# A change to a kernel

A Trainium2 kernel in raw Bass. Each change is traced through the code before it is run; then its result is given, and at the end why.

## The inputs

From the reference program:

~~~python
kernel_name = 'mk_cond_seq_d1_seqx_r4_af4df1'
~~~

The reference program's inputs, by name, type and shape:

~~~text
x: float32 [16, 256, 256]
cond_1024: float32 [16, 256]
L0_cond_ln_g: float32 [256]
L0_cond_ln_b: float32 [256]
L0_cond_Wg: float32 [256, 256]
L0_cond_bg: float32 [256]
L0_cond_Wb: float32 [256, 256]
L0_cond_bb: float32 [256]
L0_cond_Wqkv: float32 [768, 256]
L0_cond_bqkv: float32 [768]
L0_cond_Wp: float32 [256, 256]
L0_cond_bp: float32 [256]
L0_cond_W1: float32 [1024, 256]
L0_cond_b1: float32 [1024]
L0_cond_W2: float32 [256, 1024]
L0_cond_b2: float32 [256]
~~~

## The kernel

This version passes the check below. Parts that the changes do not touch are left out, as marked.

~~~python
from contextlib import ExitStack
import concourse.bass as bass
from concourse import mybir
F32 = mybir.dt.float32
F32R = mybir.dt.float32r
F16 = mybir.dt.float16
BF16 = mybir.dt.bfloat16
ALU = mybir.AluOpType
ACT = mybir.ActivationFunctionType
AX = mybir.AxisListType
P = 128
B, N, D, H = 16, 256, 256, 16
HD = D // H
KT = D // P
TT = N // P
HH = H // 2
EPS = 1e-5
MAX_ROW = P - 2
PART_ROW = (0, 4, 1, 5)
VC = 2 * HD
PV_SLOTS = (10, 2)
Q_SLOTS, K_SLOTS, V_SLOTS, P_SLOTS = (0, 1, 3, 4), (4, 5, 5, 6), (7, 7, 8, 8), (12, 13, 14, 15)
S_MT1, S_AH, S_MT0, S_XT = 1, 10, 9, 10
S_QH, S_KH, S_VH = 5, 7, 9
WARM = (10, 4, 4, 4)
V_FIRST = ((4, 5, 6, 6), (9, 10, 11, 12))
X_FIRST = 10
PIECE = 2
NSTK = 8
NX = 6
S_O1, S_O0 = 3, 12
def cond_block(nc, x, condT, vectors, WgT, WbT, WqkvT, WpT, bp, out):
    gb_dram = nc.dram_tensor("gb_rows", (B, 2 * D), F32, kind="Internal").ap()
    with ExitStack() as ctx:
        def sb(name, shape, dt=F32):
            return ctx.enter_context(nc.sbuf_tensor(name, shape, dt))
        def pb(name):
            return ctx.enter_context(nc.psum_tensor(name, [P, 512], F32))
        def sem(name):
            return ctx.enter_context(nc.semaphore(name))
        wqkv = sb("wqkv", [P, KT, 3 * D])
# ... lines 42 to 44 left out
        wp_h = sb("wp_h", [P, KT, D], F32R)
        wp_l = sb("wp_l", [P, KT, D], F32R)
        wg = sb("wg", [P, KT, D])
# ... lines 48 to 55 left out
        ident = sb("ident", [P, P])
# ... lines 57 to 80 left out
        m_l = sb("m_l", [HH * TT, 2, P], F32R)
        p32 = sb("p32", [P, H, KT * N])
        oT = sb("oT", [P, 2, 2 * N])
        rec = sb("rec", [P, TT, HH, 1])
        o_rows = sb("o_rows", [P, 2, N])
        o_sums, att = wg, wqkv[:, :, 0:D]
        aT_h = sb("aT_h", [P, KT, N], F32R)
        aT_l = sb("aT_l", [P, KT, N], F32R)
        gb = sb("gb", [P, 2, 2 * D])
# ... lines 90 to 95 left out
        sa_ps = [pb("sa0"), pb("sa1")]
        pv_ps = [pb("pv0"), pb("pv1")]
        m0, m1 = pb("m0"), pb("m1")
# ... lines 99 to 165 left out
        pv_done = sem("pv_done")
        oT_ready = sem("oT_ready")
        o_in = [sem("o_in0"), sem("o_in1")]
        rec_ready = sem("rec_ready")
        att_ready = sem("att_ready")
        aTh_ready = sem("aTh_ready")
        aTl_ready = sem("aTl_ready")
        proj_done = sem("proj_done")
        h1_ready = sem("h1_ready")
        pvt_done = sem("pvt_done")
        aT1_done = sem("aT1_done")
        aTth_ready = sem("aTth_ready")
        aTtl_ready = sem("aTtl_ready")
        oTt_ready = sem("oTt_ready")
        ot_done = sem("ot_done")
        rect_ready = sem("rect_ready")
# ... lines 182 to 189 left out
        def wait(eng, s, value):
            if value > 0:
                eng.wait_ge(s, value)
        def raw(ap):
            return ap.bitcast(F32)
        def has(a):
            return 0 <= a < B
        def first(a):
            return a == 0
        def half(a):
            return a // 2
        def par(a):
            return a % 2
        def max_sent(a, g):
            return 32 * (half(a) + (1 if g or par(a) else 0)) if a >= 0 else 0
        def xbuf(a):
            return xa[:, a % NX]
        def steps(body, first=-1, last=B - 1):
            for b in range(first, last):
                body(b)
# ... lines 210 to 213 left out
        def _(sp):
# ... lines 215 to 234 left out
                for n in (low, low + 2) if t == 0 else (2 * low, 2 * low + 1):
                    sp.dma_start(raw((qst, kst)[t][PART_ROW[n]:P:P // HD, p, g * HH:(g + 1) * HH, :]),
                                 raw(src)).then_inc(s, 16)
            def send_out(a, g):
                if not has(a):
                    return
                sp.wait_ge(oT_ready, 2 * a + g + 1)
                wait(sp, aTh_ready, 1 * a)
                wait(sp, aTl_ready, 1 * a)
                for n, dst in enumerate((o_rows, o_sums)):
                    sp.dma_start(dst[:, g, :], oT[n:P:2, g, :]).then_inc(o_in[g], 16)
            def stack(a, g):
                if not has(a):
                    return
                for t in range(2):
                    for low in range(2):
                        send(a, g, t, low)
            def step(b):
                if has(b - 1) or has(b) and not first(b):
                    stack(b + 1, 1)
                if has(b + 4) and has(b):
                    wait(sp, xn_ready, 1 * (b + 2) + 1)
                    wait(sp, h1_ready, 1 * (b - 2) + 1)
                    sp.dma_start(xbuf(b + 4), x_t[b + 4]).then_inc(x_in[(b + 4) % 4], 16)
                send_out(b - 1, 1)
                if has(b):
                    stack(b + 2, 0)
                if first(b + 1):
                    for t in range(2):
                        for low in range(2):
                            send(1, 1, t, low)
                if first(b + 1):
                    sp.wait_ge(gbrow_ready, 1)
                    sp.dma_start(gb_dram, gbrow[:]).then_inc(gb_out, 16)
                if has(b - 1):
                    wait(sp, y_ready, 1 * (b - 3) + 1)
                    if first(b - 1):
                        sp.wait_ge(gb_out, 16)
                    sp.dma_start(gb[:, par(b - 1)], gb_dram[b - 1].rearrange("(a n) -> a n", a=1)
                                 .broadcast_to([P, 2 * D])).then_inc(gb_in[par(b - 1)], 16)
                send_out(b, 0)
                if has(b - 2):
                    wait(sp, y_ready, 1 * (b - 2) + 1)
                    sp.dma_start(out_t[b - 2], y[:, par(b - 2)]).then_inc(y_out[par(b - 2)], 16)
# ... lines 279 to 298 left out
        def _(pool):
# ... lines 300 to 303 left out
            def maxima(a, g):
                if not has(a):
                    return
                wait(pool, ml_ready, 2 * a + g + 1)
                p = par(a)
                for r, m in ((0, m_h), (1, m_l)):
                    pool.dma_start(raw(qst[MAX_ROW + r:MAX_ROW + 1 + r, p, g * HH:(g + 1) * HH, :])
                                 .rearrange("a h (t n) -> a (h t) n", t=TT),
                                 raw(m[:, g, :])).then_inc(max_in[g][p], 16)
# ... lines 313 to 319 left out
            def add_bias(a):
                if first(a):
                    pool.wait_ge(bias_ready, 1)
                wait(pool, xn_ready, 1 * a + 1)
                pool.tensor_tensor(xbuf(a), xbuf(a),
                                   bias_b[:].rearrange("p (a n) -> p a n", a=1).broadcast_to([P, TT, D]),
                                   ALU.add).then_inc(xdb_ready, 1)
            def add_beta(a):
                wait(pool, gb_in[par(a)], 16 * (half(a) + 1))
                wait(pool, h1_ready, 1 * a + 1)
                wait(pool, y_ready, 1 * (a - 1) + 1)
                pool.tensor_tensor(h1b[:], h1[:], gb[:, par(a), D:2 * D].rearrange("p (a n) -> p a n", a=1)
                                   .broadcast_to([P, TT, D]), ALU.add).then_inc(h1b_ready, 1)
            def rstd_out(a):
                wait(pool, ln2_step, 4 * a + 3)
                wait(pool, y_ready, 1 * a)
                pool.tensor_tensor(rstd[:, 1], vare[:, 1], minus_half[:, 1], ALU.pow).then_inc(rstd_ready, 1)
            def low_h(a):
                if not has(a):
                    return
                wait(pool, hTh_ready, 1 * a + 1)
                pool.tensor_tensor(hT_l[:, par(a)], hT[:], hT_h[:, par(a)], ALU.subtract).then_inc(hTl_ready, 1)
            def low_att(a):
                wait(pool, aTh_ready, 1 * a + 1)
                pool.tensor_tensor(aT_l[:], o_rows[:], aT_h[:], ALU.subtract).then_inc(aTl_ready, 1)
            def low_full(a, t, ready):
                pool.wait_ge(full_ready, t + 1)
                pool.tensor_tensor(qk_l[:, par(a), t].rearrange("p g n -> p (g n)"), p32[:, H - 2 + t, :],
                                   qk_h[:, par(a), t].rearrange("p g n -> p (g n)"), ALU.subtract).then_inc(ready, 1)
            def step(b):
                for h in range(H):
                    if h == 5 and has(b):
                        one, two = has(b + 3), has(b - 2)
                        if one:
                            wait(pool, v_step, 3 * (b + 3) + 3)
                            wait(pool, xn_ready, 1 * (b + 3))
                        if two:
                            wait(pool, ln2_step, 4 * (b - 2) + 3)
                            wait(pool, y_ready, 1 * (b - 2))
                        which = slice(0 if one else 1, 2 if two else 1)
                        pool.tensor_tensor(rstd[:, which], vare[:, which], minus_half[:, which],
                                           ALU.pow).then_inc(rstd_ready, 1)
                    if first(b + 1) and h == 0:
                        low_full(1, 0, ql_ready)
                        rstd_x(2)
                        norm_x(2)
                    if first(b + 1) and h == 5:
                        low_full(1, 1, kl_ready)
                        pool.wait_ge(wph_ready, 1)
                        pool.tensor_tensor(wp_l[:], wp[:], wp_h[:], ALU.subtract).then_inc(wpl_ready, 1)
                    if h == 3:
                        maxima(b, 1)
                    if h == 10 and has(b - 1):
                        low_att(b - 1)
                    if h == 11 and has(b):
                        maxima(b + 1, 0)
                    if h == 6 and has(b - 2):
                        add_beta(b - 2)
                    if h == 5 and has(b + 3) and has(b):
                        norm_x(b + 3)
                    if h == 0 and has(b - 1):
                        add_bias(b - 1)
                    if h in (13, 14) and b == B - 2:
                        add_bias(b + h - 13)
                    if h == 12:
                        low_h(b + 3)
            def ones_k(p, first_h, last_h):
                for h in range(first_h, last_h, PIECE):
                    o = pool.memset(raw(kst[:, p, h:h + PIECE, :]).rearrange("p h n -> p (h n)"), 1.0)
                return o
# ... lines 390 to 410 left out
            steps(step)
            maxima(B - 1, 1)
            rstd_out(B - 3)
            add_beta(B - 3)
            low_att(B - 2)
            add_beta(B - 2)
            rstd_out(B - 2)
            wait(pool, gb_in[par(B - 1)], 16 * (half(B - 1) + 1))
# ... lines 419 to 423 left out
        def _(act):
# ... lines 425 to 430 left out
            def high_max(a, g, ps):
                wait(act, mT_done, 2 * a + g + 1)
                if a == 1 and g == 0:
                    act.wait_ge(max_first, 32)
                else:
                    wait(act, max_in[g][1 - par(a)], max_sent(a - 1, g))
                nc.scalar.activation(m_h[:, g, :], ps[0:HH * TT, 0:P], ACT.Copy, scale=-1.0).then_inc(mh_ready, 1)
# ... lines 438 to 455 left out
            def high_v(a, ps):
                wait(act, v_done, 1 * a + 1)
                wait(act, pv_done, 2 * (a - 1))
                nc.scalar.activation(v_st[:, par(a), :, :, 0:VC:2],
                                     ps[:].rearrange("p (t h d) -> p t h d", t=TT, h=H),
                                     ACT.Copy).then_inc(v_ready, 1)
            def evict_out(a, g):
                if not has(a):
                    return
                wait(act, pv_done, 2 * a + g + 1)
                wait(act, o_in[g], 32 * a)
                nc.scalar.activation(oT[:, g, :], pv_ps[g][:], ACT.Copy).then_inc(oT_ready, 1)
            def step(b):
                for h in range(H):
                    if h == S_O1:
                        evict_out(b - 1, 1)
# ... lines 472 to 484 left out
                            act.dma_start(raw(qst[MAX_ROW + r:MAX_ROW + 1 + r, 0, 0:HH, :])
                                          .rearrange("a h (t n) -> a (h t) n", t=TT),
                                          raw(m[:, 0, :])).then_inc(max_first, 16)
                    if h == S_AH and has(b - 1):
                        wait(act, att_ready, 2 * (b - 1) + 2)
                        wait(act, proj_done, 1 * (b - 2) + 1)
                        nc.scalar.activation(aT_h[:].rearrange("p k n -> p (k n)"),
                                             o_rows[:].rearrange("p k n -> p (k n)"), ACT.Copy).then_inc(aTh_ready, 1)
                    if h == S_VH and has(b + 1) and has(b - 1):
                        high_v(b + 1, m0)
                    if h == (X_FIRST if first(b + 1) else S_XT) + 1 and has(b + 3):
# ... lines 496 to 574 left out
                nc.scalar.activation(p32[:, h, :], last_st[h % 4][:], ACT.Exp).then_inc(exp_done, 1)
                if h == 1:
                    high_max(B - 1, 1, pv_ps[0])
            act.wait_ge(pvt_done, 1)
            wait(act, o_in[1], 32 * (B - 1))
            nc.scalar.activation(oT[:, 1, 0:N], pv_ps[1][:, 0:N], ACT.Copy).then_inc(oTt_ready, 1)
            act.wait_ge(pvt_done, 2)
            nc.scalar.activation(oT[:, 1, N:2 * N], m0[:, 0:N], ACT.Copy).then_inc(oTt_ready, 1)
            wait(act, att_ready, 2 * B - 1)
            wait(act, proj_done, B - 1)
            nc.scalar.activation(aT_h[:, 0, :], o_rows[:, 0, :], ACT.Copy).then_inc(aTth_ready, 1)
            act.wait_ge(aT1_done, 1)
            nc.scalar.activation(aT_h[:, 1, :], pv_ps[1][:, 0:N], ACT.Copy).then_inc(aTth_ready, 1)
        @block.vector
        def _(dve):
# ... lines 590 to 599 left out
            def low_max(a, g):
                if not has(a):
                    return
                wait(dve, mh_ready, 2 * a + g + 1)
                dve.scalar_tensor_tensor(out=m_l[:, g, :], in0=((pv_ps[1] if first(a) else m1), pv_ps[0])[g][0:HH * TT, 0:P], scalar=-1.0,
                                         in1=m_h[:, g, :], op0=ALU.mult, op1=ALU.subtract).then_inc(ml_ready, 1)
            def normalise(a, g, stage):
                if not has(a):
                    return
                if stage == 0:
                    wait(dve, o_in[g], 32 * (a + 1))
                    dve.reciprocal(o_sums[:, g, :], o_sums[:, g, :]).then_inc(rec_ready, 1)
                if stage == 1:
                    wait(dve, rec_ready, 2 * a + g + 1)
                    dve.tensor_tensor(o_rows[:, g, :], o_rows[:, g, :], o_sums[:, g, :],
                                      ALU.mult).then_inc(att_ready, 1)
            def low_qk(a, t, ps, hi_ready, lo_ready):
                if not has(a):
                    return
                wait(dve, hi_ready, 1 * a + 1)
                if t == 0:
                    wait(dve, stack_in[1][par(a)], 16 * NSTK * half(a))
                    wait(dve, stack_in[0][par(a)], 16 * NSTK * half(a))
                for g in range(KT):
                    o = dve.scalar_tensor_tensor(out=qk_l[:, par(a), t, g, :], in0=ps[:, g * N:(g + 1) * N],
                                                 scalar=vecs[:, 4 + t, g:g + 1], in1=qk_h[:, par(a), t, g, :],
                                                 op0=ALU.add, op1=ALU.subtract)
                o.then_inc(lo_ready, 1)
            def norm1(a, stage):
                if not has(a):
                    return
                if stage == 0:
                    wait(dve, x_in[a % 4], 16 * (a // 4 + 1))
                    for t in range(TT):
                        o = dve.bn_stats(stats[:, t, :], xbuf(a)[:, t, :])
                    o.then_inc(v_step, 1)
                if stage == 1:
                    wait(dve, v_step, 3 * a + 1)
                    wait(dve, xn_ready, 1 * a)
                    dve.memset(pause[:], 0.0)
                    for t in range(TT):
                        o = dve.bn_aggr(mv[:, t, :], stats[:, t, :])
                    o.then_inc(v_step, 1)
                if stage == 2:
                    wait(dve, v_step, 3 * a + 2)
                    dve.tensor_scalar(vare[:, 0], mv[:, :, 1], EPS, None, ALU.add).then_inc(v_step, 1)
                if stage == 3:
                    wait(dve, rstd_ready, 1 * a + 1)
                    wait(dve, xnT_done, 1 * a)
                    for t in range(TT):
                        o = dve.tensor_scalar(xn[:, t, :], xbuf(a)[:, t, :], mv[:, t, 0:1], rstd[:, 0, t:t + 1],
                                              ALU.subtract, ALU.mult)
                    o.then_inc(xn_ready, 1)
# ... lines 653 to 659 left out
            def low_h_direct(a):
                wait(dve, hTh_ready, 1 * a + 1)
                wait(dve, hT_ready, 1 * a + 1)
                dve.tensor_tensor(hT_l[:, par(a)], hT[:], hT_h[:, par(a)], ALU.subtract).then_inc(hTl_ready, 1)
            def residual(a, stage):
                if not has(a):
                    return
                if stage == 0:
                    wait(dve, proj_done, 1 * a + 1)
                    wait(dve, xdb_ready, 1 * a + 1)
                    wait(dve, h1b_ready, 1 * a)
                    dve.tensor_tensor(h1[:].rearrange("p t n -> p (t n)"), m1[:],
                                      xbuf(a).rearrange("p t n -> p (t n)"), ALU.add).then_inc(h1_ready, 1)
                if stage == 1:
                    wait(dve, h1_ready, 1 * a + 1)
                    for t in range(TT):
                        o = dve.bn_stats(stats2[:, t, :], h1[:, t, :])
                    o.then_inc(ln2_step, 1)
                if stage == 2:
                    wait(dve, ln2_step, 4 * a + 1)
                    dve.memset(pause[:], 0.0)
                    for t in range(TT):
                        o = dve.bn_aggr(mv2[:, t, :], stats2[:, t, :])
                    o.then_inc(ln2_step, 1)
                if stage == 3:
                    wait(dve, ln2_step, 4 * a + 2)
                    dve.tensor_scalar(vare[:, 1], mv2[:, :, 1], EPS, None, ALU.add).then_inc(ln2_step, 1)
                if stage == 4:
                    wait(dve, y_out[par(a)], 16 * half(a))
                    wait(dve, gb_in[par(a)], 16 * (half(a) + 1))
                    for t in range(TT):
                        o = dve.scalar_tensor_tensor(out=y[:, par(a), t, :], in0=h1[:, t, :], scalar=mv2[:, t, 0:1],
                                                     in1=gb[:, par(a), 0:D], op0=ALU.subtract, op1=ALU.mult)
                    o.then_inc(ln2_step, 1)
                if stage == 5:
                    wait(dve, ln2_step, 4 * a + 4)
                    wait(dve, rstd_ready, 1 * a + 6)
                    wait(dve, h1b_ready, 1 * a + 1)
                    for t in range(TT):
                        o = dve.scalar_tensor_tensor(out=y[:, par(a), t, :], in0=y[:, par(a), t, :],
                                                     scalar=rstd[:, 1, t:t + 1], in1=h1b[:, t, :],
                                                     op0=ALU.mult, op1=ALU.add)
                    o.then_inc(y_ready, 1)
            def last_out(a, g):
                wait(dve, pv_done, 2 * a + g + 1)
                wait(dve, o_in[g], 32 * a)
                dve.tensor_copy(oT[:, g, :], pv_ps[g][:]).then_inc(oT_ready, 1)
            def last_high_att(a):
                wait(dve, att_ready, 2 * a + 2)
                wait(dve, proj_done, 1 * (a - 1) + 1)
                dve.tensor_copy(aT_h[:], o_rows[:]).then_inc(aTh_ready, 1)
            def low_att_half(k):
                whole = (o_rows[:, 0, :], pv_ps[1][:, 0:N])[k]
                wait(dve, aTth_ready, k + 1)
                dve.tensor_tensor(aT_l[:, k, :], whole, aT_h[:, k, :], ALU.subtract).then_inc(aTtl_ready, 1)
            def normalise_half(c):
                sums = (sa_ps[0], pv_ps[0])[c][:, 0:N].rearrange("p (t h d) -> p t h d", t=TT, h=4)
                wait(dve, ot_done, c + 1)
                dve.reciprocal(rec[:, :, 4 * c:4 * c + 4], sums[:, :, :, 1:2]).then_inc(rect_ready, 1)
                wait(dve, rect_ready, c + 1)
                dve.tensor_tensor(att[:, :, P:2 * P].rearrange("p t (j d c) -> p c t j d", j=4, c=2)[:, c],
                                  sums[:, :, :, 0:VC:2], rec[:, :, 4 * c:4 * c + 4].broadcast_to([P, TT, 4, HD]),
                                  ALU.mult).then_inc(attt_ready, 1)
            def set_up_rows():
                dve.wait_ge(gbrow_done, 1)
                dve.tensor_copy(gbrow[:], pv_ps[0][0:B, :]).then_inc(gbrow_ready, 1)
            def step(b):
                between = {
                    (2, 1): [lambda: low_max(b, 1), lambda: normalise(b - 1, 0, 0)],
                    (3, 0): [lambda: residual(b - 2, 0), lambda: normalise(b - 1, 0, 1), lambda: residual(b - 2, 1)],
                    (4, 0): [lambda: residual(b - 2, 2)],
                    (4, 1): [lambda: residual(b - 2, 3)],
                    (5, 1): [lambda: low_qk(b + 2, 0, m0, qh_ready, ql_ready)],
                    (7, 0): [lambda: normalise(b - 1, 1, 0)],
                    (7, 1): [lambda: low_qk(b + 2, 1, m1, kh_ready, kl_ready)],
                    (8, 0): [lambda: normalise(b - 1, 1, 1)],
                    (9, 1): [lambda: residual(b - 2, 4)],
                    (12, 1): [lambda: norm1(b + 4, 0)],
                    (13, 1): [lambda: norm1(b + 4, 1)],
                    (14, 1): [lambda: norm1(b + 4, 2)],
                    (11, 0): [lambda: low_max(b + 1, 0), lambda: residual(b - 2, 5)],
                }
                if first(b):
                    between[(1, 1)] = between.pop((2, 1))
                if first(b + 1):
                    for slot in ((4, 0), (4, 1), (5, 1), (7, 1), (11, 0)):
                        del between[slot]
                    between[(9, 0)] = [lambda: low_max(0, 0)]
                for h in range(H):
                    for part in between.get((h, 0), []):
                        part()
                    maximum(b + 1, h)
                    for part in between.get((h, 1), []):
                        part()
# ... lines 754 to 795 left out
            steps(step)
            residual(B - 3, 0)
            low_max(B - 1, 1)
            for stage in (1, 2, 3):
                residual(B - 3, stage)
            normalise(B - 2, 0, 0)
            normalise(B - 2, 0, 1)
            last_out(B - 2, 1)
            residual(B - 3, 4)
            normalise(B - 2, 1, 0)
            normalise(B - 2, 1, 1)
            last_high_att(B - 2)
            last_out(B - 1, 0)
            residual(B - 3, 5)
            residual(B - 2, 0)
            for stage in (1, 2, 3):
                residual(B - 2, stage)
            normalise(B - 1, 0, 0)
            normalise(B - 1, 0, 1)
            normalise_half(0)
            normalise_half(1)
            low_att_half(0)
# ... lines 818 to 840 left out
        def _(pe):
            def mm(o, l, r, start, stop):
                return nc.tensor.matmul(o, l, r, start=start, stop=stop)
            def parts(o, l_h, l_l, r_h, r_l, k):
                for n, (l, r) in enumerate(((l_h, r_h), (l_l, r_h), (l_h, r_l))):
                    last = mm(o, l, r, k == 0 and n == 0, k == KT - 1 and n == 2)
                return last
# ... lines 848 to 858 left out
                          wqkv_l[:, k, 2 * D:3 * D], k)
                if quarter == 3:
                    o.then_inc(v_done, 1)
            def project_out(quarter):
                t, k = quarter // KT, quarter % KT
                o = parts(m1[:, t * D:(t + 1) * D], aT_h[:, k, t * P:(t + 1) * P],
                          aT_l[:, k, t * P:(t + 1) * P], wp_h[:, k, :], wp_l[:, k, :], k)
                if quarter == 3:
                    o.then_inc(proj_done, 1)
            def scores_max(a, h):
                if not has(a):
# ... lines 870 to 891 left out
            def weigh(b, g):
                p = par(b)
                wait(pe, exp_done, 16 * b + HH * (g + 1))
                wait(pe, oT_ready, 2 * b + g - 1)
                if g == 0:
                    wait(pe, v_ready, 1 * b + 1)
                    wait(pe, ml_ready, 2 * b + 2)
                if first(b):
                    pe.wait_ge((v_ones_ready, bias_ready)[g], 1)
                for q in range(2):
                    for k in range(TT):
                        for j in range(4):
                            h = HH * g + 4 * q + j
                            o = mm(pv_ps[g][32 * j:32 * j + VC, q * N:(q + 1) * N], v_st[:, p, k, h, :],
                                   p32[:, h, k * N:(k + 1) * N], k == 0, k == TT - 1)
                o.then_inc(pv_done, 1)
            def warm_up(n):
                for _ in range(n):
                    mm(sa_ps[1][:], zeros[:, 0:P], zeros[:], True, True)
            def transpose_max(a, g, ps):
# ... lines 912 to 961 left out
                            o = mm(m0[:, g * N:(g + 1) * N], l[:, k, g * P:(g + 1) * P], r[:, 1, k, :],
                                   n == 0 and g == 0 and k == 0, n == 2 and g == KT - 1 and k == KT - 1)
                o.then_inc(q_done, 1)
            def last_scores(h):
                b, p = B - 1, par(B - 1)
                if h % HH == 0:
                    wait(pe, max_in[h // HH][p], max_sent(b, h // HH))
                if h < 2:
                    wait(pe, exp_done, 16 * b + h - 1)
                elif h < 4:
                    wait(pe, max_done, 16 * b + H + h - 3)
                else:
                    wait(pe, exp_done, 16 * b + h - 3)
                for t in range(TT):
                    o = mm(last_st[h % 4][:, t * N:(t + 1) * N], kst[:, p, h, t * P:(t + 1) * P],
                           qst[:, p, h, :], True, True)
                o.then_inc(st_done, 1)
            def last_weigh(half):
                p, bank = par(B - 1), (pv_ps[1], m0)[half]
                wait(pe, exp_done, 16 * (B - 1) + 12 + 4 * half)
                if half == 0:
                    wait(pe, oT_ready, 2 * (B - 2) + 2)
                else:
                    wait(pe, v_ready, B)
                for k in range(TT):
                    for j in range(4):
                        h = HH + 4 * half + j
                        o = mm(bank[32 * j:32 * j + VC, 0:N], v_st[:, p, k, h, :],
                               p32[:, h, k * N:(k + 1) * N], k == 0, k == TT - 1)
                o.then_inc(pvt_done, 1)
            def last_project(quarters):
                for quarter in quarters:
                    if quarter == 0:
                        wait(pe, aTl_ready, B - 1)
                        wait(pe, h1_ready, B - 2)
                    project_out(quarter)
            def last_step():
                last_scores(0)
                last_scores(1)
# ... lines 1001 to 1004 left out
                weigh(B - 2, 1)
                for h in range(4, 8):
                    last_scores(h)
                for h in range(8, 11):
                    last_scores(h)
                last_scores(11)
                weigh(B - 1, 0)
                for h in range(12, 16):
                    last_scores(h)
                last_project((0, 1, 2, 3))
                last_weigh(0)
                last_weigh(1)
            def project_half(k, into):
                for t in range(TT):
# ... lines 1019 to 1024 left out
                if k == KT - 1 and into == 1:
                    o.then_inc(projb_done, 1)
            def finish():
                wait(pe, oT_ready, 2 * B - 1)
                for c, bank in ((0, sa_ps[0]), (1, pv_ps[0])):
                    pe.wait_ge(oTt_ready, c + 1)
                    for t in range(TT):
# ... lines 1032 to 1051 left out
            def step(b):
                for h in range(H):
# ... lines 1054 to 1093 left out
                    for quarter in [n for n in range(4) if P_SLOTS[n] == h and has(b - 1)]:
                        if quarter == 0 and first(b - 1):
                            pe.wait_ge(wpl_ready, 1)
                        if quarter == 0:
                            wait(pe, aTl_ready, 1 * (b - 1) + 1)
                            wait(pe, h1_ready, 1 * (b - 2) + 1)
                            wait(pe, kl_ready, (1 * (b + 2) + 1) if has(b + 2) else B)
                            wait(pe, ml_ready, 2 * min(b + 1, B - 1) + 1)
                        project_out(quarter)
                    if h < 4 and first(b + 1):
                        if h == 0:
                            pe.wait_ge(kl_ready, 1)
# ... lines 1106 to 1140 left out
def kernel(**inputs):
# ... lines 1142 to 1151 left out
    def by_rows(w):
        return np.moveaxis(w.reshape((2, 2, HH // 2, HD) + w.shape[1:]), 1, 3).reshape(w.shape)
# ... lines 1154 to 1165 left out
    args = [nc.dram_tensor(name, a.shape, mybir.dt.from_np(a.dtype), kind="ExternalInput").ap()
            for name, a in arrays.items()]
    args.append(nc.dram_tensor("out_dram", (B, N, D), F32, kind="ExternalOutput").ap())
# ... lines 1169 to 1172 left out
~~~

## The check

Each version is built for the chip and then run in the instruction-level simulator with its race detector on. The run must end, and the outputs must be finite and agree with the reference within bounds. A version can fail by a data race, a semaphore race, a deadlock, NaN or inf, wrong values, a read of memory that it has not written, or a refusal by the build. The simulator fills memory that was never written with NaN and refuses most reads of bytes that still belong to an earlier tile.

## Change 1, to the kernel above

~~~diff
--- before.py
+++ after.py
@@ -20,7 +20,9 @@
 VC = 2 * HD
 PV_SLOTS = (10, 2)
 Q_SLOTS, K_SLOTS, V_SLOTS, P_SLOTS = (0, 1, 3, 4), (4, 5, 5, 6), (7, 7, 8, 8), (12, 13, 14, 15)
-S_MT1, S_AH, S_MT0, S_XT = 1, 10, 9, 10
+S_MT1, S_MT0, S_XT = 1, 9, 10
+OUT_PRODUCTS = [(l, r, k, t) for k in range(2) for l, r in ((0, 0), (0, 1), (1, 0)) for t in range(2)]
+S_AH, S_LA = (12, 13), 9
 S_QH, S_KH, S_VH = 5, 7, 9
 WARM = (10, 4, 4, 4)
 V_FIRST = ((4, 5, 6, 6), (9, 10, 11, 12))
@@ -30,6 +32,7 @@
 NX = 6
 S_O1, S_O0 = 3, 12
 def cond_block(nc, x, condT, vectors, WgT, WbT, WqkvT, WpT, bp, out):
+    rec_dram = nc.dram_tensor("rec_rows", (2, HH // 2, 2 * N), F32, kind="Internal").ap()
     gb_dram = nc.dram_tensor("gb_rows", (B, 2 * D), F32, kind="Internal").ap()
     with ExitStack() as ctx:
         def sb(name, shape, dt=F32):
@@ -81,9 +84,10 @@
         m_l = sb("m_l", [HH * TT, 2, P], F32R)
         p32 = sb("p32", [P, H, KT * N])
         oT = sb("oT", [P, 2, 2 * N])
-        rec = sb("rec", [P, TT, HH, 1])
+        rec = sb("rec", [P, 2, TT, HH, 1])
         o_rows = sb("o_rows", [P, 2, N])
-        o_sums, att = wg, wqkv[:, :, 0:D]
+        sums = sb("sums", [P, 2, HH * N // P])
+        o_rec, att = wg, wqkv[:, :, 0:D]
         aT_h = sb("aT_h", [P, KT, N], F32R)
         aT_l = sb("aT_l", [P, KT, N], F32R)
         gb = sb("gb", [P, 2, 2 * D])
@@ -166,13 +170,19 @@
         pv_done = sem("pv_done")
         oT_ready = sem("oT_ready")
         o_in = [sem("o_in0"), sem("o_in1")]
+        sums_in = [sem("sums_in0"), sem("sums_in1")]
+        rec_out = [sem("rec_out0"), sem("rec_out1")]
+        rec_in = [sem("rec_in0"), sem("rec_in1")]
+        o_done = sem("o_done")
         rec_ready = sem("rec_ready")
         att_ready = sem("att_ready")
+        attT_done = sem("attT_done")
         aTh_ready = sem("aTh_ready")
         aTl_ready = sem("aTl_ready")
         proj_done = sem("proj_done")
         h1_ready = sem("h1_ready")
         pvt_done = sem("pvt_done")
+        aT0_done = sem("aT0_done")
         aT1_done = sem("aT1_done")
         aTth_ready = sem("aTth_ready")
         aTtl_ready = sem("aTtl_ready")
@@ -235,20 +245,38 @@
                 for n in (low, low + 2) if t == 0 else (2 * low, 2 * low + 1):
                     sp.dma_start(raw((qst, kst)[t][PART_ROW[n]:P:P // HD, p, g * HH:(g + 1) * HH, :]),
                                  raw(src)).then_inc(s, 16)
+            def by_transfer(a, g):
+                return has(a) and 2 * a + g < 2 * B - 3
             def send_out(a, g):
-                if not has(a):
+                if not by_transfer(a, g):
                     return
                 sp.wait_ge(oT_ready, 2 * a + g + 1)
-                wait(sp, aTh_ready, 1 * a)
-                wait(sp, aTl_ready, 1 * a)
-                for n, dst in enumerate((o_rows, o_sums)):
-                    sp.dma_start(dst[:, g, :], oT[n:P:2, g, :]).then_inc(o_in[g], 16)
+                wait(sp, rec_out[g], 16 * a)
+                sp.dma_start(sums[:, g, :], oT[1:P:32, g, :]).then_inc(sums_in[g], 16)
+                wait(sp, aTh_ready, 2 * (a - 1) + g + 1)
+                wait(sp, aTl_ready, 2 * (a - 1) + g + 1)
+                sp.dma_start(o_rows[:, g, :], oT[0:P:2, g, :]).then_inc(o_in[g], 16)
+            def store_rec(a, g):
+                if not by_transfer(a, g):
+                    return
+                sp.wait_ge(rec_ready, 2 * a + g + 1)
+                sp.dma_start(rec_dram[g], sums[:, g, :]).then_inc(rec_out[g], 16)
+            def spread_rec(a, g):
+                if not by_transfer(a, g):
+                    return
+                sp.wait_ge(rec_out[g], 16 * (a + 1))
+                wait(sp, att_ready, 2 * (a - 1) + g + 1)
+                for c in range(2):
+                    sp.dma_start(o_rec[c:P:2, g, :], rec_dram[g, :, c * N:(c + 1) * N]
+                                 .rearrange("j (d n) -> j d n", d=1).broadcast_to([HH // 2, HD, N])).then_inc(rec_in[g], 16)
             def stack(a, g):
                 if not has(a):
                     return
                 for t in range(2):
                     for low in range(2):
                         send(a, g, t, low)
+                        if g == 0 and t == 0 and low == 0:
+                            spread_rec(a - 3, 1)
             def step(b):
                 if has(b - 1) or has(b) and not first(b):
                     stack(b + 1, 1)
@@ -257,8 +285,13 @@
                     wait(sp, h1_ready, 1 * (b - 2) + 1)
                     sp.dma_start(xbuf(b + 4), x_t[b + 4]).then_inc(x_in[(b + 4) % 4], 16)
                 send_out(b - 1, 1)
+                store_rec(b - 1, 0)
+                store_rec(b - 1, 1)
+                spread_rec(b - 1, 0)
                 if has(b):
                     stack(b + 2, 0)
+                if not has(b + 2):
+                    spread_rec(b - 1, 1)
                 if first(b + 1):
                     for t in range(2):
                         for low in range(2):
@@ -339,9 +372,10 @@
                     return
                 wait(pool, hTh_ready, 1 * a + 1)
                 pool.tensor_tensor(hT_l[:, par(a)], hT[:], hT_h[:, par(a)], ALU.subtract).then_inc(hTl_ready, 1)
-            def low_att(a):
-                wait(pool, aTh_ready, 1 * a + 1)
-                pool.tensor_tensor(aT_l[:], o_rows[:], aT_h[:], ALU.subtract).then_inc(aTl_ready, 1)
+            def low_att(a, g):
+                wait(pool, aTh_ready, 2 * a + g + 1)
+                pool.tensor_tensor(aT_l[:, g, :], o_rows[:, g, :], aT_h[:, g, :],
+                                   ALU.subtract).then_inc(aTl_ready, 1)
             def low_full(a, t, ready):
                 pool.wait_ge(full_ready, t + 1)
                 pool.tensor_tensor(qk_l[:, par(a), t].rearrange("p g n -> p (g n)"), p32[:, H - 2 + t, :],
@@ -369,10 +403,10 @@
                         pool.tensor_tensor(wp_l[:], wp[:], wp_h[:], ALU.subtract).then_inc(wpl_ready, 1)
                     if h == 3:
                         maxima(b, 1)
-                    if h == 10 and has(b - 1):
-                        low_att(b - 1)
                     if h == 11 and has(b):
                         maxima(b + 1, 0)
+                    if h == 11 and has(b - 1):
+                        low_att(b - 1, 0)
                     if h == 6 and has(b - 2):
                         add_beta(b - 2)
                     if h == 5 and has(b + 3) and has(b):
@@ -383,6 +417,8 @@
                         add_bias(b + h - 13)
                     if h == 12:
                         low_h(b + 3)
+                    if h == 13 and has(b - 1):
+                        low_att(b - 1, 1)
             def ones_k(p, first_h, last_h):
                 for h in range(first_h, last_h, PIECE):
                     o = pool.memset(raw(kst[:, p, h:h + PIECE, :]).rearrange("p h n -> p (h n)"), 1.0)
@@ -411,8 +447,8 @@
             steps(step)
             maxima(B - 1, 1)
             rstd_out(B - 3)
+            low_att(B - 2, 0)
             add_beta(B - 3)
-            low_att(B - 2)
             add_beta(B - 2)
             rstd_out(B - 2)
             wait(pool, gb_in[par(B - 1)], 16 * (half(B - 1) + 1))
@@ -463,8 +499,13 @@
                 if not has(a):
                     return
                 wait(act, pv_done, 2 * a + g + 1)
-                wait(act, o_in[g], 32 * a)
+                wait(act, sums_in[g], 16 * a)
+                wait(act, o_in[g], 16 * a)
                 nc.scalar.activation(oT[:, g, :], pv_ps[g][:], ACT.Copy).then_inc(oT_ready, 1)
+            def high_att(a, g):
+                wait(act, att_ready, 2 * a + g + 1)
+                wait(act, proj_done, 1 * (a - 1) + 1)
+                nc.scalar.activation(aT_h[:, g, :], o_rows[:, g, :], ACT.Copy).then_inc(aTh_ready, 1)
             def step(b):
                 for h in range(H):
                     if h == S_O1:
@@ -485,11 +526,9 @@
                             act.dma_start(raw(qst[MAX_ROW + r:MAX_ROW + 1 + r, 0, 0:HH, :])
                                           .rearrange("a h (t n) -> a (h t) n", t=TT),
                                           raw(m[:, 0, :])).then_inc(max_first, 16)
-                    if h == S_AH and has(b - 1):
-                        wait(act, att_ready, 2 * (b - 1) + 2)
-                        wait(act, proj_done, 1 * (b - 2) + 1)
-                        nc.scalar.activation(aT_h[:].rearrange("p k n -> p (k n)"),
-                                             o_rows[:].rearrange("p k n -> p (k n)"), ACT.Copy).then_inc(aTh_ready, 1)
+                    for g in range(2):
+                        if h == S_AH[g] and has(b - 1):
+                            high_att(b - 1, g)
                     if h == S_VH and has(b + 1) and has(b - 1):
                         high_v(b + 1, m0)
                     if h == (X_FIRST if first(b + 1) else S_XT) + 1 and has(b + 3):
@@ -575,14 +614,16 @@
                 nc.scalar.activation(p32[:, h, :], last_st[h % 4][:], ACT.Exp).then_inc(exp_done, 1)
                 if h == 1:
                     high_max(B - 1, 1, pv_ps[0])
+                if h == S_LA:
+                    high_att(B - 2, 0)
             act.wait_ge(pvt_done, 1)
-            wait(act, o_in[1], 32 * (B - 1))
+            act.wait_ge(o_done, 1)
             nc.scalar.activation(oT[:, 1, 0:N], pv_ps[1][:, 0:N], ACT.Copy).then_inc(oTt_ready, 1)
             act.wait_ge(pvt_done, 2)
             nc.scalar.activation(oT[:, 1, N:2 * N], m0[:, 0:N], ACT.Copy).then_inc(oTt_ready, 1)
-            wait(act, att_ready, 2 * B - 1)
+            act.wait_ge(aT0_done, 1)
             wait(act, proj_done, B - 1)
-            nc.scalar.activation(aT_h[:, 0, :], o_rows[:, 0, :], ACT.Copy).then_inc(aTth_ready, 1)
+            nc.scalar.activation(aT_h[:, 0, :], sa_ps[1][:, 0:N], ACT.Copy).then_inc(aTth_ready, 1)
             act.wait_ge(aT1_done, 1)
             nc.scalar.activation(aT_h[:, 1, :], pv_ps[1][:, 0:N], ACT.Copy).then_inc(aTth_ready, 1)
         @block.vector
@@ -603,16 +644,29 @@
                 wait(dve, mh_ready, 2 * a + g + 1)
                 dve.scalar_tensor_tensor(out=m_l[:, g, :], in0=((pv_ps[1] if first(a) else m1), pv_ps[0])[g][0:HH * TT, 0:P], scalar=-1.0,
                                          in1=m_h[:, g, :], op0=ALU.mult, op1=ALU.subtract).then_inc(ml_ready, 1)
-            def normalise(a, g, stage):
-                if not has(a):
-                    return
-                if stage == 0:
-                    wait(dve, o_in[g], 32 * (a + 1))
-                    dve.reciprocal(o_sums[:, g, :], o_sums[:, g, :]).then_inc(rec_ready, 1)
-                if stage == 1:
-                    wait(dve, rec_ready, 2 * a + g + 1)
-                    dve.tensor_tensor(o_rows[:, g, :], o_rows[:, g, :], o_sums[:, g, :],
-                                      ALU.mult).then_inc(att_ready, 1)
+            def reciprocal(a, g):
+                if not has(a):
+                    return
+                wait(dve, sums_in[g], 16 * (a + 1))
+                dve.reciprocal(sums[:, g, :], sums[:, g, :]).then_inc(rec_ready, 1)
+            def normalise(a, g):
+                if not has(a):
+                    return
+                wait(dve, o_in[g], 16 * (a + 1))
+                wait(dve, rec_in[g], 32 * (a + 1))
+                dve.tensor_tensor(o_rows[:, g, :], o_rows[:, g, :], o_rec[:, g, :], ALU.mult).then_inc(att_ready, 1)
+            def by_rows(t, g):
+                return att[:, t, g * P:(g + 1) * P].rearrange("p (j d c) -> p c j d", j=HH // 2, c=2)
+            def normalise_tokens(a, g):
+                by_head = pv_ps[g][:].rearrange("p (t h d) -> p t h d", t=TT, h=HH)
+                wait(dve, o_done, 2 * (a - B + 2) + g)
+                dve.reciprocal(rec[:, g], by_head[:, :, :, 1:2]).then_inc(rec_ready, 1)
+                wait(dve, rec_ready, 2 * a + g + 1)
+                for t in range(TT):
+                    o = dve.tensor_tensor(by_rows(t, g), by_head[:, t, :, 0:VC:2].rearrange("p (c j) d -> p c j d", c=2),
+                                          rec[:, g, t].rearrange("p (c j) d -> p c j d", c=2)
+                                          .broadcast_to([P, 2, HH // 2, HD]), ALU.mult)
+                o.then_inc(att_ready, 1)
             def low_qk(a, t, ps, hi_ready, lo_ready):
                 if not has(a):
                     return
@@ -661,6 +715,10 @@
                 wait(dve, hTh_ready, 1 * a + 1)
                 wait(dve, hT_ready, 1 * a + 1)
                 dve.tensor_tensor(hT_l[:, par(a)], hT[:], hT_h[:, par(a)], ALU.subtract).then_inc(hTl_ready, 1)
+            def low_att(a):
+                wait(dve, aTh_ready, 2 * a + 2)
+                wait(dve, aTl_ready, 2 * a + 1)
+                dve.tensor_tensor(aT_l[:, 1, :], pv_ps[1][:, 0:N], aT_h[:, 1, :], ALU.subtract).then_inc(aTl_ready, 1)
             def residual(a, stage):
                 if not has(a):
                     return
@@ -702,37 +760,39 @@
                     o.then_inc(y_ready, 1)
             def last_out(a, g):
                 wait(dve, pv_done, 2 * a + g + 1)
-                wait(dve, o_in[g], 32 * a)
+                wait(dve, sums_in[g], 16 * (a if g else B - 1))
+                wait(dve, o_in[g], 16 * (a if g else B - 1))
                 dve.tensor_copy(oT[:, g, :], pv_ps[g][:]).then_inc(oT_ready, 1)
             def last_high_att(a):
-                wait(dve, att_ready, 2 * a + 2)
-                wait(dve, proj_done, 1 * (a - 1) + 1)
-                dve.tensor_copy(aT_h[:], o_rows[:]).then_inc(aTh_ready, 1)
+                dve.wait_ge(attT_done, 1)
+                wait(dve, aTh_ready, 2 * a + 1)
+                dve.tensor_copy(aT_h[:, 1, :], pv_ps[1][:, 0:N]).then_inc(aTh_ready, 1)
             def low_att_half(k):
-                whole = (o_rows[:, 0, :], pv_ps[1][:, 0:N])[k]
+                bank = (sa_ps[1], pv_ps[1])[k]
                 wait(dve, aTth_ready, k + 1)
-                dve.tensor_tensor(aT_l[:, k, :], whole, aT_h[:, k, :], ALU.subtract).then_inc(aTtl_ready, 1)
+                dve.tensor_tensor(aT_l[:, k, :], bank[:, 0:N], aT_h[:, k, :], ALU.subtract).then_inc(aTtl_ready, 1)
             def normalise_half(c):
-                sums = (sa_ps[0], pv_ps[0])[c][:, 0:N].rearrange("p (t h d) -> p t h d", t=TT, h=4)
+                by_head = (sa_ps[0], pv_ps[0])[c][:, 0:N].rearrange("p (t h d) -> p t h d", t=TT, h=4)
                 wait(dve, ot_done, c + 1)
-                dve.reciprocal(rec[:, :, 4 * c:4 * c + 4], sums[:, :, :, 1:2]).then_inc(rect_ready, 1)
+                dve.reciprocal(rec[:, 1, :, 4 * c:4 * c + 4], by_head[:, :, :, 1:2]).then_inc(rect_ready, 1)
                 wait(dve, rect_ready, c + 1)
                 dve.tensor_tensor(att[:, :, P:2 * P].rearrange("p t (j d c) -> p c t j d", j=4, c=2)[:, c],
-                                  sums[:, :, :, 0:VC:2], rec[:, :, 4 * c:4 * c + 4].broadcast_to([P, TT, 4, HD]),
+                                  by_head[:, :, :, 0:VC:2], rec[:, 1, :, 4 * c:4 * c + 4].broadcast_to([P, TT, 4, HD]),
                                   ALU.mult).then_inc(attt_ready, 1)
             def set_up_rows():
                 dve.wait_ge(gbrow_done, 1)
                 dve.tensor_copy(gbrow[:], pv_ps[0][0:B, :]).then_inc(gbrow_ready, 1)
             def step(b):
                 between = {
-                    (2, 1): [lambda: low_max(b, 1), lambda: normalise(b - 1, 0, 0)],
-                    (3, 0): [lambda: residual(b - 2, 0), lambda: normalise(b - 1, 0, 1), lambda: residual(b - 2, 1)],
+                    (2, 1): [lambda: low_max(b, 1), lambda: reciprocal(b - 1, 0)],
+                    (3, 0): [lambda: residual(b - 2, 0), lambda: residual(b - 2, 1)],
                     (4, 0): [lambda: residual(b - 2, 2)],
                     (4, 1): [lambda: residual(b - 2, 3)],
                     (5, 1): [lambda: low_qk(b + 2, 0, m0, qh_ready, ql_ready)],
-                    (7, 0): [lambda: normalise(b - 1, 1, 0)],
+                    (7, 0): [lambda: reciprocal(b - 1, 1)],
                     (7, 1): [lambda: low_qk(b + 2, 1, m1, kh_ready, kl_ready)],
-                    (8, 0): [lambda: normalise(b - 1, 1, 1)],
+                    (10, 1): [lambda: normalise(b - 1, 0)],
+                    (11, 1): [lambda: normalise(b - 1, 1)],
                     (9, 1): [lambda: residual(b - 2, 4)],
                     (12, 1): [lambda: norm1(b + 4, 0)],
                     (13, 1): [lambda: norm1(b + 4, 1)],
@@ -796,22 +856,21 @@
             steps(step)
             residual(B - 3, 0)
             low_max(B - 1, 1)
+            reciprocal(B - 2, 0)
             for stage in (1, 2, 3):
                 residual(B - 3, stage)
-            normalise(B - 2, 0, 0)
-            normalise(B - 2, 0, 1)
             last_out(B - 2, 1)
+            normalise(B - 2, 0)
+            normalise_tokens(B - 2, 1)
+            last_high_att(B - 2)
+            low_att(B - 2)
             residual(B - 3, 4)
-            normalise(B - 2, 1, 0)
-            normalise(B - 2, 1, 1)
-            last_high_att(B - 2)
             last_out(B - 1, 0)
             residual(B - 3, 5)
             residual(B - 2, 0)
+            normalise_tokens(B - 1, 0)
             for stage in (1, 2, 3):
                 residual(B - 2, stage)
-            normalise(B - 1, 0, 0)
-            normalise(B - 1, 0, 1)
             normalise_half(0)
             normalise_half(1)
             low_att_half(0)
@@ -859,10 +918,14 @@
                           wqkv_l[:, k, 2 * D:3 * D], k)
                 if quarter == 3:
                     o.then_inc(v_done, 1)
-            def project_out(quarter):
-                t, k = quarter // KT, quarter % KT
-                o = parts(m1[:, t * D:(t + 1) * D], aT_h[:, k, t * P:(t + 1) * P],
-                          aT_l[:, k, t * P:(t + 1) * P], wp_h[:, k, :], wp_l[:, k, :], k)
+            def project_out(a, quarter):
+                for l, r, k, t in OUT_PRODUCTS[3 * quarter:3 * quarter + 3]:
+                    if (l, r, t) == (0, 0, 0):
+                        wait(pe, aTh_ready, 2 * a + k + 1)
+                    if (l, t) == (1, 0):
+                        wait(pe, aTl_ready, 2 * a + k + 1)
+                    o = mm(m1[:, t * D:(t + 1) * D], (aT_h, aT_l)[l][:, k, t * P:(t + 1) * P], (wp_h, wp_l)[r][:, k, :],
+                           (l, r, k, t) == OUT_PRODUCTS[0], (l, r, k, t) == OUT_PRODUCTS[-1])
                 if quarter == 3:
                     o.then_inc(proj_done, 1)
             def scores_max(a, h):
@@ -905,6 +968,13 @@
                             o = mm(pv_ps[g][32 * j:32 * j + VC, q * N:(q + 1) * N], v_st[:, p, k, h, :],
                                    p32[:, h, k * N:(k + 1) * N], k == 0, k == TT - 1)
                 o.then_inc(pv_done, 1)
+            def out_by_token(a, g):
+                wait(pe, oT_ready, 2 * a + g + 1)
+                for t in range(TT):
+                    for c in range(2):
+                        o = nc.tensor.transpose(pv_ps[g][:, t * N + c * P:t * N + (c + 1) * P],
+                                                oT[:, g, c * N + t * P:c * N + (t + 1) * P], ident[:])
+                o.then_inc(o_done, 1)
             def warm_up(n):
                 for _ in range(n):
                     mm(sa_ps[1][:], zeros[:, 0:P], zeros[:], True, True)
@@ -962,6 +1032,11 @@
                             o = mm(m0[:, g * N:(g + 1) * N], l[:, k, g * P:(g + 1) * P], r[:, 1, k, :],
                                    n == 0 and g == 0 and k == 0, n == 2 and g == KT - 1 and k == KT - 1)
                 o.then_inc(q_done, 1)
+            def turn_att(a):
+                wait(pe, att_ready, 2 * a + 2)
+                for t in range(TT):
+                    o = nc.tensor.transpose(pv_ps[1][:, t * P:(t + 1) * P], att[:, t, P:2 * P], ident[:])
+                o.then_inc(attT_done, 1)
             def last_scores(h):
                 b, p = B - 1, par(B - 1)
                 if h % HH == 0:
@@ -980,7 +1055,7 @@
                 p, bank = par(B - 1), (pv_ps[1], m0)[half]
                 wait(pe, exp_done, 16 * (B - 1) + 12 + 4 * half)
                 if half == 0:
-                    wait(pe, oT_ready, 2 * (B - 2) + 2)
+                    wait(pe, aTl_ready, 2 * (B - 1))
                 else:
                     wait(pe, v_ready, B)
                 for k in range(TT):
@@ -992,9 +1067,8 @@
             def last_project(quarters):
                 for quarter in quarters:
                     if quarter == 0:
-                        wait(pe, aTl_ready, B - 1)
                         wait(pe, h1_ready, B - 2)
-                    project_out(quarter)
+                    project_out(B - 2, quarter)
             def last_step():
                 last_scores(0)
                 last_scores(1)
@@ -1005,13 +1079,16 @@
                 weigh(B - 2, 1)
                 for h in range(4, 8):
                     last_scores(h)
+                out_by_token(B - 2, 1)
                 for h in range(8, 11):
                     last_scores(h)
+                turn_att(B - 2)
                 last_scores(11)
                 weigh(B - 1, 0)
                 for h in range(12, 16):
                     last_scores(h)
                 last_project((0, 1, 2, 3))
+                out_by_token(B - 1, 0)
                 last_weigh(0)
                 last_weigh(1)
             def project_half(k, into):
@@ -1025,7 +1102,10 @@
                 if k == KT - 1 and into == 1:
                     o.then_inc(projb_done, 1)
             def finish():
-                wait(pe, oT_ready, 2 * B - 1)
+                wait(pe, att_ready, 2 * B - 1)
+                for t in range(TT):
+                    o = nc.tensor.transpose(sa_ps[1][:, t * P:(t + 1) * P], att[:, t, 0:P], ident[:])
+                o.then_inc(aT0_done, 1)
                 for c, bank in ((0, sa_ps[0]), (1, pv_ps[0])):
                     pe.wait_ge(oTt_ready, c + 1)
                     for t in range(TT):
@@ -1095,11 +1175,10 @@
                         if quarter == 0 and first(b - 1):
                             pe.wait_ge(wpl_ready, 1)
                         if quarter == 0:
-                            wait(pe, aTl_ready, 1 * (b - 1) + 1)
                             wait(pe, h1_ready, 1 * (b - 2) + 1)
                             wait(pe, kl_ready, (1 * (b + 2) + 1) if has(b + 2) else B)
                             wait(pe, ml_ready, 2 * min(b + 1, B - 1) + 1)
-                        project_out(quarter)
+                        project_out(b - 1, quarter)
                     if h < 4 and first(b + 1):
                         if h == 0:
                             pe.wait_ge(kl_ready, 1)
~~~

### Trace

1. Hunks in order.
- Constants: `OUT_PRODUCTS`, `S_AH=(12,13)`, `S_LA=9`.
- Memory: DRAM `rec_dram` (2,4,512); `rec` gains a group dimension; new `sums` [P,2,16]; `wg` aliased as `o_rec`. New semaphores `sums_in`, `rec_out`, `rec_in`, `o_done`, `attT_done`, `aT0_done`.
- SP: `send_out` moves sums and rows separately; `store_rec`, `spread_rec`; calls in `stack` and `step`.
- Pool: `low_att(a,g)` by half. ACT: `evict_out` waits, `high_att`, tail copy from `sa_ps[1]`.
- DVE: `reciprocal`, `normalise`, `normalise_tokens`, `low_att`, tail reorder.
- PE: `project_out` order and flags, `out_by_token`, `turn_att`, `last_weigh`, `finish`.

2. Layout of the reciprocals. `oT[1:P:32, g, :]` takes partitions 1, 33, 65, 97 with 512 values each, 2048 in all, into `sums[:, g, :]`, 128×16. `rec_dram[g]` is 4×512, the same flat order. The row move `oT[0:P:2]` puts row 32j+2d, column half c, on `o_rows` partition 32j+2d+c. `o_rec[c:P:2]` has 64 partitions, and item (j,d) lands on 32j+2d+c with `rec_dram[g, j, c*N+n]`. They agree. Unequal DMA shapes with equal counts already occur in the old 64×512 to 128×256 move. Partitions are reached only through dim 0 on the SBUF side.

3. DRAM ordering. The Trainium skill's DMA page says that queue order does not order a dependent DMA, and that the full completion count does. `spread_rec` waits `rec_out[g] >= 16*(a+1)`, so the store has landed. May `store_rec(a,g)` overwrite rows still read by `spread_rec(a-1,g)`? It waits `rec_ready >= 2*a+g+1`; on DVE `reciprocal(a,g)` follows `normalise(a-1,g)`, which waited `rec_in[g] >= 32*a`, both spreads complete. Closed.

4. Reuse of `sums`, `o_rows`, `o_rec`, `oT`. `sums` is refilled after `rec_out[g] >= 16*a`. `o_rows[g]` is refilled after `aTh_ready` and `aTl_ready` reach 2(a-1)+g+1, its last readers. `o_rec[g]` waits `att_ready >= 2*(a-1)+g+1`. In `evict_out`, ACT rewrites `oT[g]` only after both DMAs, `sums_in[g]` and `o_in[g]` at 16a. Each `rec_in` round is 32, and the next cannot start before its waiter has passed.

5. First trips. At b=-1 and b=0 no batch b-1 exists, so the new calls return. At b=1, a=0, the old-value waits are 0 or negative and are skipped. `reciprocal(0,0)` waits 16, `normalise(0,0)` waits 16 and 32. `rec_ready` becomes 1, 2 and `att_ready` 1, 2.

6. Could a middle trip, b=5, lock? SP sends (4,1) after the ACT eviction at h=3. `store_rec(4,0)` waits 9, from DVE slot 2. `store_rec(4,1)` waits 10, from slot 7, whose input was sent just before. `spread_rec(4,0)` follows, then the first send of `stack(7,0)`, then `spread_rec(4,1)`. The visible q and k conversions for batch 7 sit at DVE slots 5 and 7, before `normalise` at 10 and 11. The internals of `send` are left out. ACT copies halves at 12 and 13, Pool subtracts at 11 and 13. PE needs high half 0 at 12, low half 0 at 13, high half 1 at 14, low half 1 at 15. No printed cycle.

7. `project_out` flags. Twelve products, three per quarter; only the first has start, and t=1 first writes columns 256–511 without it. The Trainium skill's PSUM page says that start clears the whole bank over the written quadrants, and clear bits overwrite. M=128 covers all four quadrants, so t=1 begins cleanly. Products with `aT_h[k]` follow the `(0,0,0)` wait, and those with `aT_l[k]` follow the `(1,0)` wait. The `aTh_ready` copy itself waited `proj_done`, which protects the old operands; Pool inherits that.

8. SP at the end. `by_transfer` admits up to (14,0), value 28 < 29. Its store and spread need SP step 15. The SP driver is left out; the unchanged need for the old (14,1) and (15,0) sends through `step` is consistent with later steps, but that is not proof. `spread_rec(13,1)` occurs at b=14 through `not has(b + 2)`.

9. Tail of batch 14. `reciprocal(14,0)` makes `rec_ready` 29. `last_out(14,1)` makes `oT_ready` 30; ACT's 29 is ordered before it through the transfer that `sums_in[0]` reports. `normalise(14,0)` gives `att_ready` 29. PE `out_by_token(14,1)` waits 30 and makes `o_done` 1; DVE waits 2·0+1=1, then `rec_ready` 30 and `att_ready` 30. `turn_att` waits 30. ACT's `high_att(14,0)` after h=9 depends on scores issued before `turn_att`, so that wait does not block it. DVE waits `aTh_ready >= 29`, raises 30; Pool raises `aTl_ready` 29 and DVE then 30. `last_weigh(0)` waits 30 before overwriting `pv_ps[1]`.

10. Transposed layout. The output column is t·256+c·128+32j+e, hence head 4c+j, which `by_head` reads; e=1 is the sum. `by_rows` writes column 32j+2d+c, the `o_rows` partition order. The broadcast is [P,2,4,16] on both inputs, one PSUM and one SBUF tensor, three free dims. All operands of the transposes are F32 and the outputs lie in PSUM. Legal.

11. Tail of batch 15. `last_out(15,0)` waits `pv_done` 31 and both DMA counts 240, giving `oT_ready` 31. DVE then needs `proj_done` 15 for `residual(14,0)`; PE issues `last_project` before `out_by_token(15,0)`. `o_done` 2 matches 2·1+0; `rec_ready` and `att_ready` reach 31. `finish` waits 31, which also releases `pv_ps[0]`. `normalise_half` overwrites `att[:, :, P:2P]` and `rec[:, 1]`, after DVE waited `attT_done`.

12. Is `sa_ps[1]` free for the new transpose? `last_weigh(1)` waited `exp_done` 16·15+16, so every exponential has read its score bank. ACT then waits `aT0_done` and DVE waits `aTth_ready` 1. `warm_up` also writes this bank, and its callers, like the target banks of `project_half`, are left out; this stays the unseen risk. ACT finishes both `oTt_ready` copies before waiting `aT0_done`, while PE transposes first and then waits `oTt_ready`: no cycle.

13. Could `att`, aliased on `wqkv[:, :, 0:D]`, be overwritten too early? The columns are the q weights, and the projections read the copies `wqkv_h` and `wqkv_l`, made from them before the steps. `o_rec` on `wg` is written later than `o_sums` was. Growth is 192 bytes per partition, and the total cannot be formed.

14. Weighing: no printed line fails. The riskiest new access is the `sa_ps[1]` transpose in `finish`, closed on the printed side by `exp_done` in `last_weigh(1)` and by `aT0_done`. The DRAM round trip is closed by `rec_out` and `rec_in`. The forecast is a pass, with some doubt left to the omitted `finish` lines and SP driver.

Verdict before the run: it passes the check (chance of passing: 82 in 100).

### Result

The version passed the check.

## Why change 1 passed

A near version failed with a semaphore race:

~~~text
SemaphoreRace: PE (I-7644) waits for semaphore $192 aTl_ready >= 29, which can be met by Pool (I-1441) (incremented it to 29) and also by DVE (I-4193) (incremented it to 30): on hardware the wait may pass after either.
~~~

From that version to this one:

~~~diff
--- before.py
+++ after.py
@@ -718,4 +718,5 @@
             def low_att(a):
                 wait(dve, aTh_ready, 2 * a + 2)
+                wait(dve, aTl_ready, 2 * a + 1)
                 dve.tensor_tensor(aT_l[:, 1, :], pv_ps[1][:, 0:N], aT_h[:, 1, :], ALU.subtract).then_inc(aTl_ready, 1)
             def residual(a, stage):
~~~

The most fragile place is the count `aTl_ready` for batch B - 2 = 14, the only batch whose two halves come from two engines. Pool's `low_att(B - 2, 0)` writes `aT_l[:, 0, :]` and raises it from 28 to 29. DVE's `low_att(B - 2)` writes `aT_l[:, 1, :]` and raises it to 30. The PE wait `wait(pe, aTl_ready, 2 * a + k + 1)` asks for 29 at k = 0 and means Pool's half.

The near version lacks only `wait(dve, aTl_ready, 2 * a + 1)`. DVE's remaining wait, `aTh_ready` at 30, does not involve Pool's subtraction: Pool needs only `aTh_ready` at 29. Either increment could therefore come first. The message says this: PE (I-7644) waits for 29, which Pool (I-1441) or DVE (I-4193) can meet. That wait is likely the one in `project_out(B - 2, quarter)`. If DVE came first, PE could read half 0 before Pool wrote it (not run on a chip).

With the line, DVE cannot raise the count until it holds 29, so 29 can only be Pool's and 30 only DVE's. `last_weigh(0)`, which waits for 30, then has both halves finished before it overwrites `pv_ps[1]`. The rule, that a wait must not be satisfiable by either of two unordered increments, comes from the message. The neighbouring count `aTh_ready` has the same guard: `last_high_att` waits for ACT's 29 before DVE adds 30.

The trace in hindsight. Step 9 comes closest to the deciding place: "Pool raises `aTl_ready` 29 and DVE then 30". The order is true, but no line is quoted for it, and the waits of DVE's `low_att` are not tested. The last step instead ranks the `sa_ps[1]` transpose as riskiest, so the pass rests partly on an order stated without its guard. Step 9 does give an ordering argument for another mixed count, `oT_ready` at 29.

Steps 6, 8 and 12 lean on left-out lines: the inside of `send`, the SP driver, and the callers of `warm_up` with the banks of `project_half`. The pass settles these doubts for the simulator's check only.

To carry over. When a change splits one producer's work between two engines that increment the same semaphore, check that the later increment is ordered after the earlier one wherever a wait counts only the earlier one, especially in the tail where the engine differs from the loop.
